# A change to a kernel

A Trainium2 kernel in raw Bass. Each change is traced through the code before it is run; then its result is given, and at the end why.

## The inputs

The reference program's inputs, by name, type and shape:

~~~text
L0_attn_a_x: float32 [16, 256, 128]
L0_attn_a_Wq: float32 [128, 128]
L0_attn_a_bq: float32 [128]
L0_attn_a_Wk: float32 [128, 128]
L0_attn_a_bk: float32 [128]
L0_attn_a_Wv: float32 [128, 128]
L0_attn_a_bv: float32 [128]
L0_attn_a_W1: float32 [128, 128]
L0_attn_a_b1: float32 [128]
L0_attn_a_W2: float32 [512, 128]
L0_attn_a_b2: float32 [512]
L0_attn_a_W3: float32 [128, 512]
L0_attn_a_b3: float32 [128]
L0_attn_b_Wq: float32 [128, 128]
L0_attn_b_bq: float32 [128]
L0_attn_b_Wk: float32 [2, 128, 128]
L0_attn_b_bk: float32 [2, 128]
L0_attn_b_Wv: float32 [2, 128, 128]
L0_attn_b_bv: float32 [2, 128]
L0_attn_b_Wo: float32 [128, 128]
L0_attn_b_bo: float32 [128]
L0_attn_b_ln_g: float32 [128]
L0_attn_b_ln_b: float32 [128]
L0_ffn_router_w: float32 [8, 128]
L0_ffn_w1: float32 [8, 512, 128]
L0_ffn_w2: float32 [8, 128, 512]
L1_attn_a_in_proj_w: float32 [512, 128]
L1_attn_a_conv_w: float32 [256, 1, 4]
L1_attn_a_x_proj_w: float32 [96, 256]
L1_attn_a_dt_proj_w: float32 [256, 64]
L1_attn_a_dt_proj_b: float32 [256]
L1_attn_a_A_log: float32 [256, 16]
L1_attn_a_D: float32 [256]
L1_attn_a_out_proj_w: float32 [128, 256]
L1_attn_b_W_qkv: float32 [128, 384]
L1_attn_b_W_proj: float32 [128, 128]
L1_attn_b_b_proj: float32 [128]
L1_attn_b_lambda_q1: float32 [4]
L1_attn_b_lambda_k1: float32 [4]
L1_attn_b_lambda_q2: float32 [4]
L1_attn_b_lambda_k2: float32 [4]
L1_attn_b_subln_w: float32 [8]
L1_ffn_Wg: float32 [128, 8]
L1_ffn_W1: float32 [8, 128, 256]
L1_ffn_W2: float32 [8, 256, 128]
L2_attn_a_W_in: float32 [512, 128]
L2_attn_a_W_x: float32 [34, 256]
L2_attn_a_W_dt: float32 [256, 1]
L2_attn_a_b_dt: float32 [256]
L2_attn_a_A_log: float32 [256, 16]
L2_attn_a_B_bias: float32 [16]
L2_attn_a_C_bias: float32 [16]
L2_attn_a_B_norm_w: float32 [16]
L2_attn_a_C_norm_w: float32 [16]
L2_attn_a_rope_freqs: float32 [8]
L2_attn_a_D: float32 [256]
L2_attn_a_W_out: float32 [128, 256]
L2_attn_b_W_Q: float32 [128, 1024]
L2_attn_b_W_K: float32 [128, 1024]
L2_attn_b_W_V: float32 [128, 1024]
L2_attn_b_gn_weight: float32 [128]
L2_attn_b_gn_bias: float32 [128]
L2_ffn_signatures_raw: float32 [64, 128]
L2_ffn_knot_values: float32 [8]
L2_ffn_temperature: float32 [1]
L2_ffn_compress_w1: float32 [128, 32]
L2_ffn_compress_b1: float32 [32]
L2_ffn_compress_w2: float32 [32, 2]
L2_ffn_compress_b2: float32 [2]
L2_ffn_spline_w1: float32 [64, 2, 16]
L2_ffn_spline_b1: float32 [64, 16]
L2_ffn_spline_w2: float32 [64, 16, 1]
L2_ffn_spline_b2: float32 [64, 1]
L2_ffn_directions: float32 [64, 128]
L2_ffn_norm_gamma: float32 [128]
L2_ffn_norm_beta: float32 [128]
L2_ffn_output_scale: float32 [1]
L3_attn_a_q_w: float32 [128, 128]
L3_attn_a_kv_w: float32 [16, 128]
L3_attn_a_proj_w: float32 [128, 128]
L3_attn_a_proj_b: float32 [128]
L3_attn_b_Wq: float32 [128, 128]
L3_attn_b_bq: float32 [128]
L3_attn_b_Wk: float32 [128, 128]
L3_attn_b_bk: float32 [128]
L3_attn_b_Wv: float32 [128, 128]
L3_attn_b_bv: float32 [128]
L3_attn_b_Wo: float32 [128, 128]
L3_attn_b_bo: float32 [128]
L3_attn_b_g1: float32 [128]
L3_attn_b_be1: float32 [128]
L3_attn_b_W1: float32 [128, 512]
L3_attn_b_b1: float32 [512]
L3_attn_b_W2: float32 [512, 128]
L3_attn_b_b2: float32 [128]
L3_attn_b_g2: float32 [128]
L3_attn_b_be2: float32 [128]
L3_ffn_router_w: float32 [8, 128]
L3_ffn_router_b: float32 [8]
L3_ffn_w1: float32 [8, 1024, 128]
L3_ffn_b1: float32 [8, 1024]
L3_ffn_w2: float32 [8, 128, 512]
L3_ffn_b2: float32 [8, 128]
~~~

## The kernel

This version passes the check below. Parts that the changes do not touch are left out, as marked.

~~~python
from contextlib import ExitStack
import numpy as np
import concourse.bass as bass
from concourse import mybir
F32 = mybir.dt.float32
BF16 = mybir.dt.bfloat16
U32 = mybir.dt.uint32
I32 = mybir.dt.int32
ALU = mybir.AluOpType
ACT = mybir.ActivationFunctionType
AX = mybir.AxisListType
P = 128
BATCH, SEQ, D = 16, 256, 128
TOKENS = BATCH * SEQ
TILES = TOKENS // P
GT = 4
GROUP = GT * P
GROUPS = TILES // GT
# ... lines 19 to 24 stand in the diff
        self.sems = []
    def __enter__(self):
        self.stack.__enter__()
        return self
    def __exit__(self, *a):
        return self.stack.__exit__(*a)
    def sb(self, name, shape, dt=F32):
        return self.stack.enter_context(self.nc.sbuf_tensor(f"{self.name}_{name}", shape, dt))
    def ps(self, name, shape, dt=F32):
        return self.stack.enter_context(self.nc.psum_tensor(f"{self.name}_{name}", shape, dt))
    def two(self, name, shape):
        return [self.sb(f"{name}{m}", shape) for m in range(2)]
    def two_ps(self, name, shape):
        return [self.ps(f"{name}{m}", shape) for m in range(2)]
    def sem(self, name):
        self.sems.append(self.stack.enter_context(self.nc.semaphore(f"{self.name}_{name}")))
        return self.sems[-1]
    def clear(self):
        for sem in self.sems:
            self.nc.gpsimd.sem_clear(sem)
    def block(self):
        self.stack.callback(self.clear)
        return self.stack.enter_context(self.nc.Block())
class Core:
    def __init__(self, nc, dram):
        self.nc, self.dram = nc, dram
        self.stack = ExitStack()
        self.bufs = {}
        self.loads_started = 0
    def keep(self, name, shape, dt=F32):
        self.bufs[name] = self.stack.enter_context(self.nc.sbuf_tensor(name, shape, dt))
        return self.bufs[name]
def flat(ap):
    return ap.rearrange("p a n -> p (a n)")
def tile(buf, t):
    return flat(buf[:, bass.ds(t, 1), :])
def load_first(nc, k):
    NT, NC = 64, 8
    NS = NC + NT
    PART = TILES // 4
    with Scope(nc, "load") as s:
# ... lines 66 to 70 left out
        def _(sp):
# ... lines 72 to 75 left out
            sp.dma_start(k.ident[:], k.dram["c_ident"]).then_inc(ident_loaded, 16)
            sp.wait_ge(ident_loaded, 16)
        @block.gpsimd
        def _(pool):
            nc.gpsimd.memset(k.PICK[:], 0.0)
# ... lines 81 to 104 left out
def load_rest(nc, k, sp):
# ... lines 106 to 112 left out
    sp.dma_start(k.rows_x[TOKENS:TOKENS + P, :], flat(k.PICK[:])[:, 0:D]).then_inc(k.rows_stored, 16)
    for h in range(2):
        for first in range(0, 24, fill_tiles):
# ... lines 116 to 133 left out
def layer_norm(nc, k, name, project=None, n_out=0, loads=(), store_rows=False):
    with Scope(nc, name) as s:
# ... lines 136 to 139 left out
        chunks = [(0, TILES)] if stats_taken else [(0, 2 * GT), (2 * GT, 4 * GT), (4 * GT, TILES)]
# ... lines 141 to 143 left out
        turned = [s.ps(f"turned{i}", [P, GROUP]) for i in range(3)]
        WIDE = 72
        proj = [s.ps(f"proj{i}", [P, 512]) for i in range(3)]
        moments, ready = s.sem("moments"), s.sem("ready")
# ... lines 148 to 165 left out
        def _(dve):
# ... lines 167 to 182 left out
            def invert(c):
                some = slice(*chunks[c])
                dve.wait_ge(ready, c + 1)
# ... lines 186 to 215 left out
            def turn(g):
                pe.wait_ge(rows_ready, g + 1)
                if g >= 3:
                    pe.wait_ge(cols_ready, g - 2)
                for j in range(GT):
                    last = nc.tensor.transpose(turned[g % 3][:, j * P:(j + 1) * P], k.XN[:, g * GT + j, :], k.ident[:])
                last.then_inc(turned_ready, 1)
# ... lines 223 to 242 left out
        def _(act):
            def root(c):
                act.wait_ge(moments, c + 1)
                nc.scalar.activation(rstd[:, slice(*chunks[c])], rstd[:, slice(*chunks[c])], ACT.Sqrt).then_inc(ready, 1)
# ... lines 247 to 252 left out
            for g in range(GROUPS):
                act.wait_ge(turned_ready, g + 1)
                nc.scalar.copy(k.XNT[:, g * GROUP:(g + 1) * GROUP], turned[g % 3][:]).then_inc(cols_ready, 1)
# ... lines 256 to 263 left out
class NormInside:
    def __init__(self, nc, k, s, turned):
        self.nc, self.k, self.turned = nc, k, turned
# ... lines 267 to 270 left out
        self.rows_ready, self.turned_up, self.cols_ready = s.sem("norm_rows_ready"), s.sem("norm_turned_up"), s.sem("norm_cols_ready")
# ... lines 272 to 299 left out
    def act_cols(self, act, first, last):
        for g in range(first, last):
            act.wait_ge(self.turned_up, g + 1)
            self.nc.scalar.copy(self.k.XNT[:, g * GROUP:(g + 1) * GROUP], self.turned[g % 2]).then_inc(self.cols_ready, 1)
    def pe_turn(self, pe, first, last):
        for g in range(first, last):
# ... lines 306 to 308 left out
            for j in range(GT):
                turned = self.nc.tensor.transpose(self.turned[g % 2][:, j * P:(j + 1) * P], self.k.XN[:, g * GT + j, :], self.k.ident[:])
            turned.then_inc(self.turned_up, 1)
# ... lines 312 to 338 left out
def softmax8(nc, k, name, top2_first, bias=None):
    with Scope(nc, name) as s:
        shifted = s.sb("shifted", [P, TILES, 8])
# ... lines 342 to 351 left out
        def _(dve):
# ... lines 353 to 360 left out
            nc.vector.tensor_tensor(shifted[:], logits, per_tile(top[:]), ALU.subtract).then_inc(shift_ready, 1)
# ... lines 362 to 377 left out
        def _(act):
            act.wait_ge(shift_ready, 1)
            nc.scalar.activation(e[:], shifted[:], ACT.Exp).then_inc(exp_ready, 1)
def sparse_experts(nc, k, name, consts, choices, up_chunks, chunks, gated=False):
# ... lines 382 to 384 left out
    NT, NG = 2 * NH, 2 * NH // per_group
    UP = up_chunks * P
    before, carry, carry8, steps, tile_no = (consts[f"c_{n}"] for n in ("before", "carry16", "carry8", "steps", "tile_no"))
    with Scope(nc, name) as s:
# ... lines 389 to 396 left out
        xin = [grouped(k.XNT[:, i * 12 * D:(i * 12 + per_group) * D]) for i in range(2)]
        yout = [grouped(flat(buf[:])[:, 0:per_group * D]) for buf in (k.LOG, k.PICK)]
        back = s.sb("back", [P, 8, D])
        xt = [s.sb(f"xt{i}", [P, P]) for i in range(3)]
        own_w1 = [s.sb(f"own_w1{i}", [P, UP]) for i in range(3)]
        W = chunks * P
        hid = [s.sb(f"hid{i}", [P, chunks, P]) for i in range(3)]
        if gated:
            biases = k.bufs["L3_ffn_b1"]
            gates_t, spread = s.sb("gates_t", [P, 2, P]), s.sb("spread", [P, HT, D])
            gates_up, gates_turned, spread_ready = s.sem("gates_up"), s.sem("gates_turned"), s.sem("spread_ready")
            bias_up, bias_added, slots_used = s.sem("bias_up"), s.sem("bias_added"), s.sem("slots_used")
            shifted_a, shifted_b, silu = ([s.sb(f"{n}{i}", [P, chunks, P]) for i in range(3)] for n in ("shifted_a", "shifted_b", "silu"))
        turned, down = s.two_ps("turned", [P, P]), s.two_ps("down", [P, D])
        up = s.two_ps("up", [P, chunks, P])
        up_b = s.two_ps("up_b", [P, chunks, P]) if gated else None
# ... lines 413 to 421 left out
        turned_up, xt_ready, w1_ready, up_ready, shifted, silu_ready, hid_ready, down_ready, y_ready, added = (s.sem(n) for n in (
# ... lines 423 to 425 left out
        w1, w2 = k.up, k.down
        def half_of(ap):
            return ap.rearrange("p (h t) -> p h t", h=2)
        def since(engine, sem, count):
            if count > 0:
                engine.wait_ge(sem, count)
        def take_w1(engine, copy, j):
            first = engine.value_load(expert_no[0:1, j:j + 1], min_val=0, max_val=7) * UP
            since(engine, up_ready, j - 2)
            copy(own_w1[j % 3][:], w1[:, bass.ds(first, UP)]).then_inc(w1_ready, 1)
# ... lines 436 to 440 left out
        def _(dve):
# ... lines 442 to 496 left out
            def take_xt(j):
                dve.wait_ge(turned_up, j + 1)
                since(dve, up_ready, j - 2)
                nc.vector.tensor_copy(xt[j % 3][:], turned[j % 2][:]).then_inc(xt_ready, 1)
            def shift(j):
                first = nc.vector.value_load(expert_no[0:1, j:j + 1], min_val=0, max_val=7) * up_chunks
                dve.wait_ge(up_ready, j + 1)
                since(dve, silu_ready, j - 2)
                for n, (to, came) in enumerate(((shifted_b, up_b), (shifted_a, up))):
                    bias = biases[:, bass.ds(first + (1 - n) * chunks, chunks)].rearrange("p (c a) -> p c a", a=1).to_broadcast([P, chunks, P])
                    nc.vector.tensor_tensor(to[j % 3][:], came[j % 2][:], bias, ALU.add).then_inc(shifted, 1)
            def gate_hid(j):
                dve.wait_ge(silu_ready, j + 1)
                since(dve, down_ready, j - 2)
                nc.vector.tensor_tensor(hid[j % 3][:], silu[j % 3][:], shifted_b[j % 3][:], ALU.mult).then_inc(hid_ready, 1)
# ... lines 512 to 522 left out
            if gated:
                for g in range(GROUPS):
                    dve.wait_ge(bias_up, g + 1)
# ... lines 526 to 544 left out
        def _(act):
            def keep_y(j):
                act.wait_ge(down_ready, j + 1)
                g, i = divmod(j, per_group)
                if i == 0 and g >= 2:
                    act.wait_ge(kept[g % 2], 16 * (g // 2))
                nc.scalar.copy(yout[g % 2][:, i, :], down[j % 2][:]).then_inc(y_ready, 1)
# ... lines 552 to 559 left out
            for j in range(NT):
                if j + 2 < NT:
                    take_w1(nc.scalar, nc.scalar.copy, j + 2)
                if gated:
                    act.wait_ge(shifted, 2 * j + 2)
                    since(act, hid_ready, j - 2)
                    nc.scalar.activation(silu[j % 3][:], shifted_a[j % 3][:], ACT.Silu).then_inc(silu_ready, 1)
                else:
                    act.wait_ge(up_ready, j + 1)
                    since(act, down_ready, j - 2)
                    nc.scalar.activation(hid[j % 3][:], up[j % 2][:], ACT.Gelu).then_inc(hid_ready, 1)
# ... lines 571 to 575 left out
        def _(pool):
# ... lines 577 to 583 left out
            for h in range(2):
                for t in range(h * HT, (h + 1) * HT):
                    for c in range(choices):
                        if h == 1:
                            since(pool, up_ready, (t - HT) * choices + c - 2)
                        nc.gpsimd.indirect_dma_start(k.slots_x[h][0:NH * P, :], bass.IndirectOffsetOnAxis(slots[:, c, t:t + 1], 0), k.XN[:, t, :], None).then_inc(sent[h], 16)
            for n in range(2 * choices * HT):
# ... lines 591 to 596 left out
                nc.gpsimd.indirect_dma_start(back[:, n % 8, :], None, k.slots_y[h][0:NH * P, :], bass.IndirectOffsetOnAxis(slots[:, c, t:t + 1], 0)).then_inc(returned[n % 8], 16)
        @block.sync
        def _(sp):
# ... lines 600 to 602 left out
            def load(g):
                h = g // (NG // 2)
                sp.wait_ge(sent[h], 16 * (sent_start + choices * HT))
                since(sp, turned_up, (g - 1) * per_group)
                half = per_group // 2
                for part in range(2):
                    some = slice(part * half, (part + 1) * half)
                    sp.dma_start(xin[g % 2][:, some, :], rows(k.slots_x, g)[:, some, :]).then_inc(landed[g % 2][part], 16)
            load(0)
            load(1)
            for g in range(NG):
                sp.wait_ge(y_ready, (g + 1) * per_group)
                sp.dma_start(rows(k.slots_y, g), yout[g % 2]).then_inc(kept[g % 2], 16)
# ... lines 616 to 618 left out
        def _(pe):
# ... lines 620 to 623 left out
            if gated:
                for h in range(2):
                    last = nc.tensor.transpose(turned[h][:], k.GATE[:, h * HT:(h + 1) * HT, :].rearrange("p t e -> p (t e)"), k.ident[:])
# ... lines 627 to 630 left out
                for g in range(GROUPS):
# ... lines 632 to 634 left out
                    nc.tensor.matmul(bias_ps[g % 4], gates_t[:, h, :], spread[:, q:q + GT, :], start=True, stop=True).then_inc(bias_up, 1)
                pe.wait_ge(bias_added, GROUPS)
            pe.wait_ge(experts_ready, 1)
            def turn(j):
                g, i = divmod(j, per_group)
                part, rest = divmod(i, per_group // 2)
                if rest == 0:
                    pe.wait_ge(landed[g % 2][part], 16 * (g // 2 + 1))
                since(pe, xt_ready, j - 1)
                nc.tensor.transpose(turned[j % 2][:], xin[g % 2][:, i, :], k.ident[:]).then_inc(turned_up, 1)
            def go_up(j):
                pe.wait_ge(xt_ready, j + 1)
                pe.wait_ge(w1_ready, j + 1)
                if gated:
                    since(pe, shifted, 2 * (j - 1))
                else:
                    since(pe, hid_ready, j - 1)
                for c in range(up_chunks):
                    out = (up, up_b)[c // chunks][j % 2]
                    last = nc.tensor.matmul(out[:, c % chunks, :], own_w1[j % 3][:, c * P:(c + 1) * P], xt[j % 3][:], start=True, stop=True)
                last.then_inc(up_ready, 1)
            def go_down(j):
                first = nc.tensor.value_load(expert_no[0:1, j:j + 1], min_val=0, max_val=7) * W
                pe.wait_ge(hid_ready, j + 1)
                since(pe, y_ready, j - 1)
                for c in range(chunks):
                    last = nc.tensor.matmul(down[j % 2][:], hid[j % 3][:, c, :], w2[:, bass.ds(first + c * D, D)], start=(c == 0), stop=(c == chunks - 1))
                last.then_inc(down_ready, 1)
# ... lines 663 to 665 left out
            for j in range(NT + 1):
# ... lines 667 to 669 left out
                    go_up(j + 1)
                if j > 0:
                    go_down(j - 1)
# ... lines 673 to 679 stand in the diff
    before, carry, steps, tile_no, pair_no, lane, tile_start, spare = (consts[f"c_{n}"] for n in (
        "before", "not_first_tile", "steps32", "tile_no71", "pair_no", "lane", "tile_start", "spare_row"))
    spare_lane, own_no = consts["c_spare_lane"], consts["c_own_no"]
    with Scope(nc, name) as s:
# ... lines 684 to 693 left out
        in_tile = [flat(k.LOG[:])[:, i * SPAN * NT:(i + 1) * SPAN * NT].bitcast(BF16).rearrange("p (v h j l) -> p v h j l", v=2, j=NT, l=2) for i in range(4)]
        raw = [k.XNT[:, 2 * SPAN * P + i * SPAN * NT // 2:2 * SPAN * P + (i + 1) * SPAN * NT // 2].bitcast(BF16).rearrange("p (h j l) -> p h j l", j=NT, l=2) for i in range(4)]
        lane2, tile_start2, pair_no16 = s.sb("lane2", [P, P, 2], BF16), s.sb("tile_start2", [P, NT, 2], BF16), s.sb("pair_no16", [P, PAIRS], BF16)
# ... lines 697 to 716 stand in the diff
        inverse = turned_ps[0][:, 0:2 * NT]
        both_values = inverse.rearrange("p (v j) -> p v j", v=2)
        finished, gates_known, weighted = s.sem("finished"), s.sem("gates_known"), s.sem("weighted")
        masked, ranked, cast, hot, lined, scaled, placed, rows_known, experts_ready = (s.sem(n) for n in (
            "masked", "ranked", "cast", "hot", "lined", "scaled", "placed", "rows_known", "experts_ready"))
        gathered, scattered = k.rows_gathered, k.rows_scattered
        moved = [k.sorted_stages * len(range(i, NT, RING)) for i in range(RING)]
        k.sorted_stages += 1
        returned = [s.sem(f"returned{i}") for i in range(TILES // PIECE)]
        turned_up, xt_ready, w1_ready, up_ready, shifted, silu_ready, hid_ready, down_ready, y_ready = (s.sem(n) for n in (
            "turned_up", "xt_ready", "w1_ready", "up_ready", "shifted", "silu_ready", "hid_ready", "down_ready", "y_ready"))
        s.sems.append(consts["landed"])
        block = s.block()
        w1, w2 = k.up, k.down
# ... lines 731 to 736 stand in the diff
            return ap[:, g * SPAN:(g + 1) * SPAN].rearrange("p (h a l) -> p h a l", a=1, l=2).to_broadcast([P, SPAN // 2, n, 2])
        def per_span(ap, n):
# ... lines 739 to 742 left out
        def _(dve):
# ... lines 744 to 803 left out
            for c in range(2):
                nc.vector.tensor_tensor(hit[:], by_token, per_tile(slot[:, c, :]), ALU.is_equal)
                dve.drain()
                nc.vector.tensor_tensor(hit[:], hit[:], k.GATE[:], ALU.mult)
# ... lines 808 to 828 stand in the diff
                nc.vector.tensor_tensor(some, some, k.XN[:, g * GT:(g + 1) * GT, :], ALU.add)
            def combine(i):
# ... lines 831 to 837 left out
                    else:
                        dve.drain()
# ... lines 840 to 850 stand in the diff
                    shift(j)
                    if 2 <= j < GROUPS + 2:
                        add_bias(j - 2)
            if gated:
# ... lines 855 to 859 left out
        def _(act):
# ... lines 861 to 864 left out
            def keep_bias(g):
                act.wait_ge(bias_up, g + 1)
# ... lines 867 to 879 stand in the diff
            nc.scalar.copy(lane2[:], twice(lane[:], P)).then_inc(cast, 1)
            nc.scalar.copy(tile_start2[:], twice(tile_start[:], NT)).then_inc(cast, 1)
            nc.scalar.copy(pair_no16[:], pair_no[:]).then_inc(cast, 1)
            nc.scalar.preload_act_table_set("silu_and_others" if gated else "gelu_and_others")
            if gated:
                act.wait_ge(gates_up, 1)
                for h in range(2):
                    last = nc.scalar.copy(gates_t[:, h, :], turned[h])
# ... lines 888 to 893 left out
            act.wait_ge(experts_ready, 1)
            take_w1(0)
# ... lines 896 to 917 stand in the diff
                h, first = divmod(i * PIECE, TILES // 2)
                for c in range(2):
                    for t in range(PIECE):
                        back = both[h][:, first + t, c, :]
                        last = nc.scalar.activation(back, back, ACT.Copy, scale=gates[:, c, i * PIECE + t:i * PIECE + t + 1])
                    last.then_inc(weighted, 1)
# ... lines 924 to 934 stand in the diff
                nc.gpsimd.tensor_tensor(spread[:],
                                        k.bufs["L3_ffn_b2"][:].rearrange("p (a d) -> p a d", a=1).to_broadcast([P, TILES // 2, D]),
# ... lines 937 to 940 left out
            for j in range(NT):
                gather(j)
                if j == LAG:
                    pool.wait_ge(rows_known, 2)
                if j >= LAG:
                    scatter(j - LAG)
            for j in range(NT - LAG, NT):
                scatter(j)
        @block.sync
        def _(sp):
            for i in range(RING):
                sp.wait_ge(scattered[i], 16 * (moved[i] + len(range(i, NT, RING))))
# ... lines 953 to 962 left out
        def _(pe):
            def add_up(g):
                if g >= 4:
                    pe.wait_ge(bias_kept, g - 3)
                h, q = divmod(g * GT, TILES // 2)
                nc.tensor.matmul(bias_ps[g % 4], gates_t[:, h, :], spread[:, q:q + GT, :], start=True, stop=True).then_inc(bias_up, 1)
# ... lines 969 to 973 left out
            if gated:
                for h in range(2):
                    last = nc.tensor.transpose(turned[h], k.GATE[:, h * 16:(h + 1) * 16, :].rearrange("p t e -> p (t e)"), k.ident[:])
# ... lines 977 to 988 left out
            if gated:
                for g in range(EARLY, GROUPS):
# ... lines 991 to 1028 stand in the diff
              ("c_pair_no", [P, 2 * TILES]), ("c_own_no", [P, 1]), ("c_lane", [P, P]), ("c_tile_start", [P, 71]), ("c_spare_row", [P, 71]), ("c_spare_lane", [P, 1])]
    bufs = {n: s.sb(n, shape) for n, shape in shapes}
    bufs["landed"], bufs["loads"] = landed, 16 * len(shapes)
# ... lines 1032 to 1044 left out
def l3_ffn(nc, k, name):
    with Scope(nc, name) as s:
# ... lines 1047 to 1049 left out
        sorted_experts(nc, k, name + "_ffn", consts, 8, 4, gated=True)
def claim_by_capacity(nc, k, name):
    cap = TOKENS // 8
    BITS = 30
    with Scope(nc, name) as s:
        before, carry, weight = s.sb("before", [P, P]), s.sb("carry", [P, 8 * TILES]), s.sb("weight", [P, 8, TILES])
# ... lines 1056 to 1058 left out
        turned, same, lines = s.sb("turned", [P, 256]), s.sb("same", [P, P]), s.sb("lines", [8, P])
# ... lines 1060 to 1062 left out
        totals, total = s.ps("totals", [P, 4]), s.ps("total", [P, 8])
        turned_ps, floors_ps = s.ps("turned_ps", [P, 256]), s.ps("floors_ps", [P, 8])
        ties_before, ties_tile = s.ps("ties_before", [P, 8 * TILES]), s.ps("ties_tile", [P, 8 * TILES])
        loaded, counted, totalled = s.sem("loaded"), s.sem("counted"), s.sem("totalled")
        tied, ranked = s.sem("tied"), s.sem("ranked")
        turned_up, lined, floored = (s.sem(n) for n in ("turned_up", "lined", "floored"))
# ... lines 1069 to 1082 left out
        def _(dve):
# ... lines 1084 to 1088 left out
            dve.wait_ge(turned_up, 1)
            nc.vector.tensor_copy(turned[:], turned_ps[:])
            dve.drain()
            for n in range(BITS // 2):
                nc.vector.tensor_tensor(cand[:], best[:].bitcast(U32).to_broadcast([P, 4]), bits[:, n, :], ALU.bitwise_or)
                dve.drain()
                for j in range(1, 4):
                    last = nc.vector.tensor_scalar(reach[:, j - 1, :], turned[:], cand[:, j:j + 1].bitcast(F32), None, ALU.is_ge, ALU.add, accum_out=counts[:, j:j + 1])
# ... lines 1097 to 1150 left out
        def _(pe):
            for h in range(2):
                last = nc.tensor.transpose(turned_ps[:, h * P:(h + 1) * P], k.GATE[:, h * 16:(h + 1) * 16, :].rearrange("p t e -> p (t e)"), k.ident[:])
            last.then_inc(turned_up, 1)
# ... lines 1155 to 1159 left out
            nc.tensor.transpose(floors_ps[:], lines[:], k.ident[0:8, 0:8]).then_inc(floored, 1)
# ... lines 1161 to 1181 left out
def l0_attn_a(nc, k, name):
    PAIRS = BATCH // 2
    with Scope(nc, name) as s:
# ... lines 1185 to 1201 left out
        rooted, unit, turned, qk_ready = s.sem("rooted"), s.sem("unit"), s.sem("turned"), s.sem("qk_ready")
        scored, exped, summed, mixed = s.sem("scored"), s.sem("exped"), s.sem("summed"), s.sem("mixed")
        h1_up, h1_ready, h2_up, h2_ready = s.sem("h1_up"), s.sem("h1_ready"), s.sem("h2_up"), s.sem("h2_ready")
        y_ready, added = s.sem("y_ready"), s.sem("added")
# ... lines 1206 to 1211 left out
        def since(engine, sem, count):
            if not isinstance(count, int) or count > 0:
                engine.wait_ge(sem, count)
# ... lines 1215 to 1218 left out
        def _(pe):
# ... lines 1220 to 1225 left out
            def turn(u, m):
                pe.wait_ge(unit, u + 1)
                for i in range(2):
                    for t in range(TPB):
                        last = nc.tensor.transpose(qkt_ps[m][:, i, t * P:(t + 1) * P], qkv[m][:, t, i * D:(i + 1) * D], k.ident[:])
                last.then_inc(turned, 1)
# ... lines 1232 to 1256 left out
            def third_layer(u, m):
# ... lines 1258 to 1262 left out
                last.then_inc(y_ready, 1)
# ... lines 1264 to 1292 left out
        def _(act):
            def keep_x(u, m):
                nc.scalar.copy(xg[m][:], k.XNT[:, bass.ds(u * SEQ, SEQ)]).then_inc(xg_ready, 1)
# ... lines 1296 to 1298 left out
            def keep_qk(u, m):
                act.wait_ge(turned, u + 1)
# ... lines 1301 to 1304 left out
            def first_relu(u, m):
                act.wait_ge(h1_up, u + 1)
                nc.scalar.activation(h1[m][:], h1_ps[m], ACT.Relu, bias=w["L0a_b1"][:]).then_inc(h1_ready, 1)
            def second_relu(u, m):
                for j in range(4):
                    if j % 2 == 0:
                        act.wait_ge(h2_up, u * 2 + (j // 2 + 1))
                    nc.scalar.activation(h2[m][:, j, :], h2_ps[:, j, :], ACT.Relu, bias=w["L0a_b2"][:, j:j + 1]).then_inc(h2_ready, 1)
# ... lines 1313 to 1335 left out
        def _(dve):
# ... lines 1337 to 1359 left out
            def add_out(u, m):
                dve.wait_ge(y_ready, u + 1)
# ... lines 1362 to 1381 left out
def l0_attn_b(nc, k, name):
# ... lines 1383 to 1385 left out
    with Scope(nc, name) as s:
# ... lines 1387 to 1408 left out
        turned_o, ont_ready, y_ready, done = s.sem("turned_o"), s.sem("ont_ready"), s.sem("y_ready"), s.sem("done")
# ... lines 1410 to 1415 left out
        def since(engine, sem, count):
            if not isinstance(count, int) or count > 0:
                engine.wait_ge(sem, count)
# ... lines 1419 to 1427 left out
        def _(pe):
            def project(u, m):
                pe.wait_ge(xg_ready, u + 1)
                since(pe, biased, u)
                for t in range(TPB):
                    xt = xg[m][:, t * P:(t + 1) * P]
# ... lines 1434 to 1448 left out
            def project_out(u, m):
# ... lines 1450 to 1454 left out
                last.then_inc(y_ready, 1)
# ... lines 1456 to 1484 left out
        def _(act):
            def keep_x(u, m):
                nc.scalar.copy(xg[m][:], k.XNT[:, bass.ds(u * SEQ, SEQ)]).then_inc(xg_ready, 1)
# ... lines 1488 to 1496 left out
            def keep_out(u, m):
                act.wait_ge(turned_o, u + 1)
                nc.scalar.activation(ont[m][:], turned_o_ps[m], ACT.Identity, bias=w["L0b_be"][:], scale=w["L0b_g"][:]).then_inc(ont_ready, 1)
# ... lines 1500 to 1517 left out
        def _(dve):
# ... lines 1519 to 1555 left out
            def add_out(u, m):
                dve.wait_ge(y_ready, u + 1)
# ... lines 1558 to 1586 left out
def l3_attn_b(nc, k, name):
    HD, CH = 8, 4
    PAIRS = BATCH // 2
    with Scope(nc, name) as s:
# ... lines 1591 to 1602 left out
        rows, at, hid = s.two("rows", [P, TPB, D]), s.two("at", [P, SEQ]), s.two("hid", [P, CH, SEQ])
# ... lines 1604 to 1615 left out
        hid_up, hid_ready, y2_ready = s.sem("hid_up"), s.sem("hid_ready"), s.sem("y2_ready")
# ... lines 1617 to 1622 left out
        def since(engine, sem, count):
            if not isinstance(count, int) or count > 0:
                engine.wait_ge(sem, count)
# ... lines 1626 to 1635 left out
        def _(pe):
# ... lines 1637 to 1668 left out
            def go_down(u, m):
                for j in range(CH):
                    pe.wait_ge(hid_ready, u * CH + (j + 1))
                    for t in range(TPB):
                        last = nc.tensor.matmul(y_ps[m][:, t, :], hid[m][:, j, t * P:(t + 1) * P], w["L3b_w2"][:, j * D:(j + 1) * D],
                                                start=False, stop=(j == CH - 1), skip_group_check=True)
                last.then_inc(y2_ready, 1)
# ... lines 1676 to 1715 left out
        def _(act):
            def keep_x(u, m):
                nc.scalar.copy(xg[m][:], k.XNT[:, bass.ds(u * SEQ, SEQ)]).then_inc(xg_ready, 1)
# ... lines 1719 to 1838 left out
def l3_attn_a(nc, k, name):
# ... lines 1840 to 1843 left out
    with Scope(nc, name) as s:
# ... lines 1845 to 1857 left out
        act_keys, dve_keys, scored, shifted = s.sem("act_keys"), s.sem("dve_keys"), s.sem("scored"), s.sem("shifted")
        exped, turned, pt_ready, o_up, o_ready = s.sem("exped"), s.sem("turned"), s.sem("pt_ready"), s.sem("o_up"), s.sem("o_ready")
# ... lines 1860 to 1872 left out
        def since(engine, sem, count):
            if not isinstance(count, int) or count > 0:
                engine.wait_ge(sem, count)
# ... lines 1876 to 2052 left out
        self.split_ready, self.y_ready = s.sem("split_ready"), s.sem("y_ready")
# ... lines 2054 to 2083 left out
    def pe_state(self, pe, g, par, n, first, last_group, between, begun=False):
# ... lines 2085 to 2165 left out
    R, TAPS = 64, 4
# ... lines 2167 to 2189 left out
        def since(engine, sem, count):
            if count > 0:
                engine.wait_ge(sem, count)
# ... lines 2193 to 2443 left out
def l2_attn_a(nc, k, name):
# ... lines 2445 to 2451 left out
    with Scope(nc, name) as s:
# ... lines 2453 to 2482 left out
        mean_up, root_ready, v_ready, turned, vt_ready = (s.sem(n) for n in ("mean_up", "root_ready", "v_ready", "turned", "vt_ready"))
# ... lines 2484 to 2489 left out
        def since(engine, sem, count):
            if count > 0:
                engine.wait_ge(sem, count)
# ... lines 2493 to 2904 left out
        def since(engine, sem, count):
            if count > 0:
                engine.wait_ge(sem, count)
# ... lines 2908 to 3076 left out
            def turn(n):
                by_cosine(n)
                by_sine(n, 0)
                by_sine(n, 1).then_inc(turn_read, 1)
                add_turned(n)
# ... lines 3082 to 3110 left out
def l2_ffn(nc, k, name):
    NT, NC, KN = 64, 8, 8
# ... lines 3113 to 3118 left out
    with Scope(nc, name) as s:
# ... lines 3120 to 3132 left out
        hid = s.sb("hid", [CH + 1, TOKENS])
# ... lines 3134 to 3140 left out
        turned, rows = s.two_ps("turned", [P, 512]), s.two_ps("rows", [P, GT, SEQ])
        comp_ps = s.ps("comp_ps", [P, 512])
        temp_ready, over_ready, over_used, scores_ready = s.sem("temp_ready"), s.sem("over_ready"), s.sem("over_used"), s.sem("scores_ready")
        ones_set, table_ready, hid_up, hid_ready = s.sem("ones_set"), s.sem("table_ready"), s.sem("hid_up"), s.sem("hid_ready")
        comp_up, comp_ready, picked, turned_up, pt_ready = s.sem("comp_up"), s.sem("comp_ready"), s.sem("picked"), s.sem("turned_up"), s.sem("pt_ready")
# ... lines 3146 to 3152 left out
        def since(engine, sem, count):
            if count > 0:
                engine.wait_ge(sem, count)
# ... lines 3156 to 3165 left out
            def turn(g):
                pe.wait_ge(hid_ready, GROUPS)
                pe.wait_ge(picked, 1 + g // (GROUPS // 2))
                since(pe, pt_ready, g - 1)
                for u in range(UNITS):
                    first = g * GT + u * TPB
                    last = nc.tensor.transpose(turned[g % 2][:, u * P:(u + 1) * P], k.PICK[:, first:first + TPB, :].rearrange("p t n -> p (t n)"), k.ident[:])
                last.then_inc(turned_up, 1)
# ... lines 3174 to 3370 left out
def l1_attn_b(nc, k, name):
    H, HD, VD, VC = 16, 4, 8, 32
    UNITS, RING, ROWS, NG = 2 * BATCH, 4, 36, 4
# ... lines 3374 to 3378 left out
    with Scope(nc, name) as s:
# ... lines 3380 to 3412 left out
        o_up, mixed_ready, turned, num_ready = s.sem("o_up"), s.sem("mixed_ready"), s.sem("turned"), s.sem("num_ready")
# ... lines 3414 to 3416 left out
        def since(engine, sem, count):
            if not isinstance(count, int) or count > 0:
                engine.wait_ge(sem, count)
# ... lines 3420 to 3480 left out
        def _(pe):
# ... lines 3482 to 3530 left out
            def turn_mixed(turn, n, c):
# ... lines 3532 to 3534 left out
                last.then_inc(turned, 1)
# ... lines 3536 to 3620 left out
        def _(act):
            act.wait_ge(consts_ready, 1)
            nc.scalar.activation(lam[:], lam[:], ACT.Exp).then_inc(exped, 1)
            for c, (g, x) in enumerate(PREP):
                act.wait_ge(proj_up, c + 1)
                nc.scalar.copy(hi[c], flat(m_ps[c % 3][:])).then_inc(hi_ready, 1)
                if x == 1:
                    act.wait_ge(v_up, g + 1)
                    nc.scalar.copy(v[:, g * GT:(g + 1) * GT, :].rearrange("p t d -> p (t d)"), flat(s_ps[g % 3][:])).then_inc(v_kept, 1)
# ... lines 3630 to 3635 left out
            def keep_num(turn, n, c):
                act.wait_ge(turned, (turn * RING + n) * NG + (c + 1))
# ... lines 3638 to 3680 left out
        def _(pool):
# ... lines 3682 to 3687 left out
            def spread_v(b, par):
                nc.gpsimd.tensor_copy(vx[par][:, :, :, 0:VD], v[:, bass.ds(b * TPB, TPB), :].rearrange("p t (h d) -> p t h d", d=VD)).then_inc(vx_ready, 1)
# ... lines 3690 to 3740 left out
        def _(dve):
# ... lines 3742 to 3762 left out
            for c in range(len(PREP)):
                dve.wait_ge(hi_ready, c + 1)
                since(dve, lo_ready, c - 1)
                nc.vector.tensor_tensor(rest[c % 2], flat(m_ps[c % 3][:]), hi[c], ALU.subtract).then_inc(rest_ready, 1)
# ... lines 3767 to 3806 left out
def layouts(inp):
# ... lines 3808 to 3882 left out
    turned, passed = np.r_[0:64:2, 128:192:2, 1:64:2, 129:192:2], np.r_[64:128, 192:256]
# ... lines 3884 to 3936 left out
def build(nc, dram, out, plan):
    k = Core(nc, dram)
    with k.stack:
# ... lines 3940 to 3943 left out
        k.PICK = k.keep("PICK", [P, TILES, 64])
# ... lines 3945 to 3948 left out
        k.stats = flat(k.LOG[:])[:, 64 * TILES:70 * TILES].rearrange("p (t s) -> p t s", s=6)
        k.stats_taken = False
        k.KEEP = flat(k.PICK[:])[:, 56 * TILES:].rearrange("p (t e) -> p t e", e=8)
        k.ident = k.keep("c_ident", [P, P])
        k.up = k.keep("up", [P, max(dram[f"L{i}_ffn_w1"].shape[1] for i in (0, 1, 3))])
        k.down = k.keep("down", [P, max(dram[f"L{i}_ffn_w2"].shape[1] for i in (0, 1, 3))])
# ... lines 3955 to 3961 stand in the diff
        k.rows_sent, k.rows_returned = ([k.stack.enter_context(nc.semaphore(f"rows_{x}{i}")) for i in range(n)] for x, n in (("sent", 2), ("returned", 8)))
        k.slots_filled, k.fills = k.stack.enter_context(nc.semaphore("slots_filled")), 0
        k.weights_landed = k.stack.enter_context(nc.semaphore("weights_landed"))
        k.resident = []
        k.resident_landed, k.stored = (k.stack.enter_context(nc.semaphore(n)) for n in ("resident_landed", "stored"))
# ... lines 3967 to 3976 left out
        for n, step in enumerate(plan):
# ... lines 3978 to 3998 left out
~~~

## The check

Each version is built for the chip and then run in the instruction-level simulator with its race detector on. The run must end, and the outputs must be finite and agree with the reference within bounds. A version can fail by a data race, a semaphore race, a deadlock, NaN or inf, wrong values, a read of memory that it has not written, or a refusal by the build. The simulator fills memory that was never written with NaN and refuses most reads of bytes that still belong to an earlier tile. The race detector takes semaphore waits and drains, with what follows from them, as order. Queue order serves between TensorE's matmuls and transposes, except in the row-tile case below; on another engine it does not order a compute instruction's write after an earlier compute instruction's read, whatever the distance. It also counts as data races, when nothing orders them, two engines on one PSUM bank and 32-partition quadrant, reads included; two matmuls from different row tiles of one tiling mode into one bank and quadrant; and two Pool instructions in which different Q7 cores both read or both write the same 16 partitions, the cores being counted from each operand's start partition. A wait on an engine's compute instruction covers its earlier compute instructions. Most reads of SBUF or PSUM bytes last written under another tensor's name are refused, padding included.

## Change 1, to the kernel above

~~~diff
--- before.py
+++ after.py
@@ -19,6 +19,7 @@
 BPG = GROUP // SEQ
 TPB = SEQ // P
 LN_EPS = 1e-5
+ROWS_RING = 14
 class Scope:
     def __init__(self, nc, name):
         self.nc, self.name, self.stack = nc, name, ExitStack()
@@ -673,7 +674,10 @@
 def sorted_experts(nc, k, name, consts, up_chunks, chunks, gated=False):
     NT = 2 * TILES + 7
     PAIRS, SPAN = 2 * TILES, 8
-    RING, LAG = 12, 10
+    RING, LAG = ROWS_RING, ROWS_RING - 2
+    HELD, UPS = 6, 2 if gated else 4
+    LEAD, DOWN_LAG = 4, 2
+    DUOS = -(-NT // 2)
     PIECE = 4
     STEP_OF_128 = 1.5 * 2.0 ** 30
     UP, W = up_chunks * P, chunks * P
@@ -697,20 +701,22 @@
         before16, ones16 = s.sb("before16", [P, P], BF16), s.sb("ones16", [P, P], BF16)
         xin = [k.XNT[:, i * D:(i + 1) * D] for i in range(RING)]
         yout = [flat(k.PICK[:])[:, i * D:(i + 1) * D] for i in range(RING)]
+        yout2 = [flat(k.PICK[:])[:, i * 2 * D:(i + 1) * 2 * D] for i in range(RING // 2)]
         both = [buf.rearrange("p (t c d) -> p t c d", c=2, d=D) for buf in (flat(k.XN[:]), k.XNT[:])]
-        xt = [s.sb(f"xt{i}", [P, P]) for i in range(3)]
-        own_w1 = [s.sb(f"own_w1{i}", [P, UP]) for i in range(3)]
-        hid = [s.sb(f"hid{i}", [P, chunks, P]) for i in range(3)]
+        xt2 = [s.sb(f"xt{i}", [P, 2 * P]) for i in range(HELD // 2)]
+        xt = [xt2[i // 2][:, i % 2 * P:(i % 2 + 1) * P] for i in range(HELD)]
+        own_w1 = [s.sb(f"own_w1{i}", [P, UP]) for i in range(HELD)]
+        hid = [s.sb(f"hid{i}", [P, chunks, P]) for i in range(HELD)]
         if gated:
             biases = k.bufs["L3_ffn_b1"]
             EARLY = 3
             gates_t, spread = s.sb("gates_t", [P, 2, P]), s.sb("spread", [P, TILES // 2, D])
             gates_up, gates_turned, spread_ready = s.sem("gates_up"), s.sem("gates_turned"), s.sem("spread_ready")
-            bias_up, bias_kept = s.sem("bias_up"), s.sem("bias_kept")
+            bias_up, bias_kept, up_a_ready = s.sem("bias_up"), s.sem("bias_kept"), s.sem("up_a_ready")
             shifted_a, shifted_b, silu = ([s.sb(f"{n}{i}", [P, chunks, P]) for i in range(3)] for n in ("shifted_a", "shifted_b", "silu"))
         turned_ps, down = s.two_ps("turned", [P, 2 * P]), s.two_ps("down", [P, 2 * P])
         turned = [b[:, 0:P] for b in turned_ps]
-        up = s.two_ps("up", [P, chunks, P])
+        up = [s.ps(f"up{i}", [P, chunks, P]) for i in range(UPS)]
         up_b = s.two_ps("up_b", [P, chunks, P]) if gated else None
         bias_ps = [flat(b[:]).rearrange("p (t d) -> p t d", d=D) for b in up + up_b] if gated else None
         before_ps, tile_ps = down[0][:], down[1][:]
@@ -731,6 +737,8 @@
         def since(engine, sem, count):
             if count > 0:
                 engine.wait_ge(sem, count)
+        def duo(n):
+            return min(2, NT - 2 * n)
         def per_tile(ap):
             return ap.rearrange("p (t a) -> p t a", a=1).to_broadcast([P, TILES, 8])
         def per_pair(ap, g, n):
@@ -808,21 +816,22 @@
                 dve.drain()
                 nc.vector.tensor_reduce(gates[:, c, :], hit[:], AX.X, ALU.add).then_inc(gates_known, 1)
                 dve.drain()
-            def take_xt(j):
-                dve.wait_ge(turned_up, j + 1)
-                since(dve, up_ready, j - 2)
-                nc.vector.tensor_copy(xt[j % 3][:], turned[j % 2]).then_inc(xt_ready, 1)
+            def take_xt(n):
+                dve.wait_ge(turned_up, n + 1)
+                since(dve, up_ready, 2 * n - HELD + 2)
+                nc.vector.tensor_copy(xt2[n % 3][:, 0:duo(n) * P], turned_ps[n % 2][:, 0:duo(n) * P]).then_inc(xt_ready, 1)
             def shift(j):
                 first = nc.vector.value_load(expert_no[0:1, j:j + 1], min_val=0, max_val=7) * up_chunks
-                dve.wait_ge(up_ready, j + 1)
                 since(dve, silu_ready, j - 2)
-                for n, (to, came) in enumerate(((shifted_b, up_b), (shifted_a, up))):
-                    bias = biases[:, bass.ds(first + (1 - n) * chunks, chunks)].rearrange("p (c a) -> p c a", a=1).to_broadcast([P, chunks, P])
+                for n, (to, came, ready) in enumerate(((shifted_a, up, up_a_ready), (shifted_b, up_b, up_ready))):
+                    dve.wait_ge(ready, j + 1)
+                    bias = biases[:, bass.ds(first + n * chunks, chunks)].rearrange("p (c a) -> p c a", a=1).to_broadcast([P, chunks, P])
                     nc.vector.tensor_tensor(to[j % 3][:], came[j % 2][:], bias, ALU.add).then_inc(shifted, 1)
             def gate_hid(j):
                 dve.wait_ge(silu_ready, j + 1)
-                since(dve, down_ready, j - 2)
-                nc.vector.tensor_tensor(hid[j % 3][:], silu[j % 3][:], shifted_b[j % 3][:], ALU.mult).then_inc(hid_ready, 1)
+                dve.wait_ge(shifted, 2 * j + 2)
+                since(dve, down_ready, j - HELD + 1)
+                nc.vector.tensor_tensor(hid[j % HELD][:], silu[j % 3][:], shifted_b[j % 3][:], ALU.mult).then_inc(hid_ready, 1)
             def add_bias(g):
                 dve.wait_ge(bias_kept, g + 1)
                 some = k.X[:, g * GT:(g + 1) * GT, :]
@@ -840,11 +849,11 @@
                 if k.out is None:
                     for t in range(i * PIECE, (i + 1) * PIECE):
                         nc.vector.bn_stats(k.stats[:, t, :], k.X[:, t, :])
-            take_xt(0)
-            take_xt(1)
+            for n in range(LEAD // 2):
+                take_xt(n)
             for j in range(NT):
-                if j + 2 < NT:
-                    take_xt(j + 2)
+                if j % 2 == 1 and j + LEAD - 1 < NT:
+                    take_xt((j + LEAD - 1) // 2)
                 if gated:
                     if j > 0:
                         gate_hid(j - 1)
@@ -867,13 +876,14 @@
                 nc.scalar.copy(k.XN[:, g * GT:(g + 1) * GT, :], bias_ps[g % 4]).then_inc(bias_kept, 1)
             def take_w1(j):
                 first = nc.scalar.value_load(expert_no[0:1, j:j + 1], min_val=0, max_val=7) * UP
-                since(act, up_ready, j - 2)
-                nc.scalar.copy(own_w1[j % 3][:], w1[:, bass.ds(first, UP)]).then_inc(w1_ready, 1)
-            def keep_y(j):
-                act.wait_ge(down_ready, j + 1)
-                if j >= RING:
-                    act.wait_ge(scattered[j % RING], 16 * (moved[j % RING] + j // RING))
-                nc.scalar.copy(yout[j % RING], down[j % 2][:, 0:D]).then_inc(y_ready, 1)
+                since(act, up_ready, j - HELD + 1)
+                nc.scalar.copy(own_w1[j % HELD][:], w1[:, bass.ds(first, UP)]).then_inc(w1_ready, 1)
+            def keep_y(n):
+                act.wait_ge(down_ready, 2 * n + duo(n))
+                for j in range(2 * n, 2 * n + duo(n)):
+                    if j >= RING:
+                        act.wait_ge(scattered[j % RING], 16 * (moved[j % RING] + j // RING))
+                nc.scalar.copy(yout2[n % (RING // 2)][:, 0:duo(n) * D], down[n % 2][:, 0:duo(n) * D]).then_inc(y_ready, 1)
             act.wait_ge(consts["landed"], consts["loads"])
             nc.scalar.copy(ones16[:], k.ones[:]).then_inc(cast, 1)
             nc.scalar.copy(before16[:], before[:]).then_inc(cast, 1)
@@ -896,22 +906,23 @@
             if gated:
                 for g in range(EARLY, GROUPS):
                     keep_bias(g)
-            take_w1(1)
+            for j in range(1, LEAD):
+                take_w1(j)
             for j in range(NT):
-                if j + 2 < NT:
-                    take_w1(j + 2)
+                if j + LEAD < NT:
+                    take_w1(j + LEAD)
                 if gated:
-                    act.wait_ge(shifted, 2 * j + 2)
+                    act.wait_ge(shifted, 2 * j + 1)
                     since(act, hid_ready, j - 2)
                     nc.scalar.activation(silu[j % 3][:], shifted_a[j % 3][:], ACT.Silu).then_inc(silu_ready, 1)
                 else:
                     act.wait_ge(up_ready, j + 1)
-                    since(act, down_ready, j - 2)
-                    nc.scalar.activation(hid[j % 3][:], up[j % 2][:], ACT.Gelu).then_inc(hid_ready, 1)
-                if j > 1:
-                    keep_y(j - 2)
-            keep_y(NT - 2)
-            keep_y(NT - 1)
+                    since(act, down_ready, j - HELD + 1)
+                    nc.scalar.activation(hid[j % HELD][:], up[j % UPS][:], ACT.Gelu).then_inc(hid_ready, 1)
+                if j % 2 == 0 and j >= DOWN_LAG + 2:
+                    keep_y((j - DOWN_LAG - 2) // 2)
+            for n in range((NT - DOWN_LAG - 1) // 2, DUOS):
+                keep_y(n)
             act.wait_ge(gates_known, 2)
             for i in range(TILES // PIECE):
                 act.wait_ge(returned[i], 16)
@@ -924,11 +935,11 @@
         @block.gpsimd
         def _(pool):
             def gather(j):
-                since(pool, turned_up, j - RING + 1)
+                since(pool, turned_up, (j - RING) // 2 + 1)
                 nc.gpsimd.indirect_dma_start(xin[j % RING], None, k.rows_x[:, :],
                                              bass.IndirectOffsetOnAxis(from_row[:, j:j + 1], 0)).then_inc(gathered[j % RING], 16)
             def scatter(j):
-                pool.wait_ge(y_ready, j + 1)
+                pool.wait_ge(y_ready, j // 2 + 1)
                 nc.gpsimd.indirect_dma_start(k.rows_y[:, :], bass.IndirectOffsetOnAxis(to_row[:, j:j + 1], 0),
                                              yout[j % RING], None).then_inc(scattered[j % RING], 16)
             if gated:
@@ -991,38 +1002,43 @@
                     add_up(g)
                 pe.wait_ge(bias_kept, GROUPS)
             pe.wait_ge(experts_ready, 1)
-            def turn(j):
-                pe.wait_ge(gathered[j % RING], 16 * (moved[j % RING] + j // RING + 1))
-                since(pe, xt_ready, j - 1)
-                nc.tensor.transpose(turned[j % 2], xin[j % RING], k.ident[:]).then_inc(turned_up, 1)
+            def turn(n):
+                since(pe, xt_ready, n - 1)
+                for i in range(duo(n)):
+                    j = 2 * n + i
+                    pe.wait_ge(gathered[j % RING], 16 * (moved[j % RING] + j // RING + 1))
+                    last = nc.tensor.transpose(turned_ps[n % 2][:, i * P:(i + 1) * P], xin[j % RING], k.ident[:])
+                last.then_inc(turned_up, 1)
             def go_up(j):
-                pe.wait_ge(xt_ready, j + 1)
+                pe.wait_ge(xt_ready, j // 2 + 1)
                 pe.wait_ge(w1_ready, j + 1)
-                if gated:
-                    since(pe, shifted, 2 * (j - 1))
-                else:
-                    since(pe, hid_ready, j - 1)
+                if not gated:
+                    since(pe, hid_ready, j - UPS + 1)
                 for c in range(up_chunks):
-                    out = (up, up_b)[c // chunks][j % 2]
-                    last = nc.tensor.matmul(out[:, c % chunks, :], own_w1[j % 3][:, c * P:(c + 1) * P], xt[j % 3][:], start=True, stop=True)
+                    if gated and c % chunks == 0 and j >= 2:
+                        pe.wait_ge(shifted, 2 * (j - 2) + 1 + c // chunks)
+                    out = (up, up_b)[c // chunks][j % UPS]
+                    last = nc.tensor.matmul(out[:, c % chunks, :], own_w1[j % HELD][:, c * P:(c + 1) * P], xt[j % HELD], start=True, stop=True)
+                    if gated and c == chunks - 1:
+                        last.then_inc(up_a_ready, 1)
                 last.then_inc(up_ready, 1)
             def go_down(j):
                 first = nc.tensor.value_load(expert_no[0:1, j:j + 1], min_val=0, max_val=7) * W
                 pe.wait_ge(hid_ready, j + 1)
-                since(pe, y_ready, j - 1)
+                since(pe, y_ready, j // 2 - 1)
                 for c in range(chunks):
-                    last = nc.tensor.matmul(down[j % 2][:, 0:D], hid[j % 3][:, c, :], w2[:, bass.ds(first + c * D, D)], start=(c == 0), stop=(c == chunks - 1))
+                    last = nc.tensor.matmul(down[j // 2 % 2][:, j % 2 * D:(j % 2 + 1) * D], hid[j % HELD][:, c, :], w2[:, bass.ds(first + c * D, D)], start=(c == 0), stop=(c == chunks - 1))
                 last.then_inc(down_ready, 1)
-            turn(0)
-            turn(1)
+            for n in range(LEAD // 2):
+                turn(n)
             go_up(0)
-            for j in range(NT + 1):
-                if j + 2 < NT:
-                    turn(j + 2)
+            for j in range(NT + DOWN_LAG):
+                if j % 2 == 0 and j + LEAD < NT:
+                    turn((j + LEAD) // 2)
                 if j + 1 < NT:
                     go_up(j + 1)
-                if j > 0:
-                    go_down(j - 1)
+                if j >= DOWN_LAG:
+                    go_down(j - DOWN_LAG)
 def sorted_consts(nc, k, s):
     landed = s.sem("consts_landed")
     shapes = [("c_before", [P, P]), ("c_not_first_tile", [P, 8 * TILES]), ("c_steps32", [P, TILES]), ("c_tile_no71", [P, 71]),
@@ -3955,7 +3971,7 @@
         k.slots_x, k.slots_y = ([nc.dram_tensor(f"slots_{x}{h}", (24 * P, D), F32, kind="Internal").ap() for h in range(2)] for x in "xy")
         k.rows_x = nc.dram_tensor("rows_x", (TOKENS + P, D), F32, kind="Internal").ap()
         k.rows_y = nc.dram_tensor("rows_y", (2 * TOKENS + 71 * P * 2, D), F32, kind="Internal").ap()
-        k.rows_gathered, k.rows_scattered = ([k.stack.enter_context(nc.semaphore(f"rows_{x}{i}")) for i in range(12)] for x in ("gathered", "scattered"))
+        k.rows_gathered, k.rows_scattered = ([k.stack.enter_context(nc.semaphore(f"rows_{x}{i}")) for i in range(ROWS_RING)] for x in ("gathered", "scattered"))
         k.sorted_stages = 0
         k.rows_stored, k.stores = k.stack.enter_context(nc.semaphore("rows_stored")), 1
         k.rows_moved = 0
~~~

### Trace

1. The hunks, in order.
- `ROWS_RING = 14`, with `RING, LAG = ROWS_RING, ROWS_RING - 2`: a ring of 14 and a scatter lag of 12, formerly 12 and 10. Added: HELD=6, UPS (2 gated, 4 not), LEAD=4, DOWN_LAG=2, DUOS=36 (NT=71).
- Buffers: `yout2` over PICK, `xt2` as three pairs, six `own_w1`, six `hid`, semaphore `up_a_ready`, and `up` with UPS banks.
- `duo(n)`: 2, or 1 for n=35.
- DVE: paired `take_xt`, `shift` with a before b, `gate_hid` with a wait on `shifted`, new prologue and cadence.
- ACT: `take_w1`, paired `keep_y`, new silu wait, new loop.
- Pool: thresholds of `gather` and `scatter`.
- - PE: paired `turn`, a split `go_up`, `go_down` into halves of the `down` tiles, new loop.
- Core: ROWS_RING semaphores for each of gathered and scattered.

2. Do the wider views stay in bounds? PICK is 32·64 = 2048 floats wide. `yout` ends at 14·128 = 1792, and KEEP starts at 56·32 = 1792, so they touch without overlapping. `yout2` ends at 7·256 = 1792. `xin` ends at XNT column 1792, and `raw` starts at 2·8·128 = 2048. Whatever else uses columns 1536..1791 of XNT or PICK would stand in lines 684-693 or 697ff, part of which is left out, so nothing can be charged there.

3. PSUM: the ungated form now has turned 2, down 2 and up 4, which is eight banks at most, the same as gated with up 2 and up_b 2. With chunks=4, one `up` is 4·128·4 = 2 KiB, one bank. `bias_ps` still has four entries, since UPS is 2 when gated.

4. SBUF grows when gated by 3·512 B (xt), 3·4 KiB (own_w1) and 3·2 KiB (hid): 19.5 KiB. The total cannot be formed from the printed lines. This remains a residual risk of a refusal.

5. Ring semaphores. Is `moved` still coherent? `len(range(i, 71, 14))` is 6 for i=0 and 5 for the others, the same in `moved`, in `turn` and in the final wait of `sp`. The lists have 14 members. Each slot has one DMA at a time: gather 14 waits turned_up (14-14)//2+1 = 1, and turn(0) itself waited for gather 0. Gather 15 waits 1, gather 16 waits 2, gather 70 waits 29 (duo 28 holds rows 56 and 57; slot 0 last held row 56). The counts are exact.

6. Transposes and xt. `turn(n)` waits xt_ready n-1, so take_xt(n-2) has emptied `turned_ps[n % 2]`; turn(2) waits 1. `take_xt(n)` waits up_ready 2n-4, covering go_up(2n-6) and go_up(2n-5), the last users of xt2[n%3]. `xt[j % HELD]` lies in pair (j%6)//2 = (j//2)%3, matching. Only the last transpose increments, and a wait on it covers the first. Trips: PE calls turn(0), turn(1), then even j from 0 to 66 gives 2..35; DVE odd j from 1 to 67 gives 2..35. The last duo has width 128 on both sides. A transpose's PSUM output is legal, and DVE copies fp32 out.

7. Weights: `since(act, up_ready, j - HELD + 1)`: take_w1(6) waits 1, the use of slot 0 by go_up(0). The prologue takes 0..3 and the loop 4..70.

8. Down and y. go_down(4) waits y_ready 1, which is keep_y(0) leaving down[0]; go_down(5) also waits 1. Does the start flag of an odd tile spoil the even half? The Trainium skill's PSUM page says that first_mm clears bits over the bank, not data. The even group is closed by then, so its sum stays. keep_y(n) waits for down_ready of both halves, so PE does not write a bank while ACT reads it. At n=7, `yout2[0]` waits scattered[0] and scattered[1] by one round, and scatter(0) and scatter(1) wait y_ready 1. The loop gives n=0..33 at j=4..70, the tail range(34, 36) gives 34 and 35. keep_y(35) waits 71, and scatter(70) waits 36. The counts balance.

9. Gated up banks. `up_a_ready` rises at c=3 and `up_ready` at c=7, on different matmuls. shift raises `shifted` to 2j+1 after a and 2j+2 after b. At c=0 go_up(j) waits 2(j-2)+1, the read of up[j%2]; at c=4 it waits 2(j-2)+2, the read of up_b[j%2]. For j<2 the earlier user is bias_ps, closed by `pe.wait_ge(bias_kept, GROUPS)`. The bias slices keep a at first and b at first+chunks, as the old (1-n) did.

10. shifted_b[j%3] is written by DVE in shift(j) and read by DVE in gate_hid(j-3): what orders the write after the read? Queue order does not count. Formerly PE's go_up(j) stood after go_down(j-3), which waited for gate_hid(j-3). With DOWN_LAG=2, the last go_down ahead of go_up(j) is go_down(j-4), so that chain now reaches only gate_hid(j-4). ACT's chain: gate_hid(j-1) waits silu_ready j, and silu(j-1) waited hid_ready j-3, again gate_hid(j-4). Through `hid_ready` alone, both fall one short. The added `dve.wait_ge(shifted, 2 * j + 2)` inside gate_hid(j-1) has value 2j, the end of shift(j-1). A wait on an engine's compute instruction covers its earlier compute instructions, and gate_hid(j-2) and gate_hid(j-3) were issued before shift(j-1). So shift(j) may write shifted_b. The same wait gives gate_hid its read of b, which silu_ready alone no longer promises.

11. Other gated slots: shifted_a[j%3] waits silu_ready j-2, which is silu(j-3). silu[j%3] waits hid_ready j-2, which is gate_hid(j-3). hid[j%6] waits down_ready j-5, which is go_down(j-6). Ungated: go_up(j) waits hid_ready j-3, freeing up[j%4] from Gelu j-4; Gelu has the same hid wait. Where the last gate_hid(70) is called stands in left-out lines 855-859.

12. Deadlock? Early: PE at iteration 0 turns duo 2 and goes up 1; DVE trip 1 takes duo 2, needing up_ready 0. At iteration 3 go_up(4) needs xt_ready 3, which that provides. Gated go_up(4) needs shifted 5 and 6, from shift(2), which needs gate_hid(1), silu(1) and shifted 3: all earlier. Middle: go_down(20) at PE iteration 22 needs y_ready 9, keep_y(8) at ACT j=20, which needs down_ready 18 (PE iteration 19) and scattered rows 2 and 3. Pool issues scatter(3) after gather(15), needing turned_up 1. PE's turn(12) at iteration 20 needs gathers 24 and 25; ahead of gather(25) stands scatter(12), needing y_ready 7, keep_y(6) at ACT j=16, down_ready 14 at PE iteration 15. Each dependence points backward. End: go_down(70) runs at iteration 72, needing y_ready 34, keep_y(33) at ACT j=70, down_ready 68 at iteration 69. It closes.

13. Weighing: no printed line leaves an access unordered, a count wrong or a cycle. The riskiest access is the DVE rewrite of shifted_b under the longer down lag; `dve.wait_ge(shifted, 2 * j + 2)` closes it. What remains is SBUF space and unseen users of the widened ring columns. The forecast is a pass.

Verdict before the run: it passes the check (chance of passing: 80 in 100).

### Result

The version passed the check. It also gave the right result on a Trainium2 chip.

## Why change 1 passed

A near version failed with a data race:

~~~text
RaceCondition: Single-core race (core 0)
READ(s13_l3_ffn_ffn_shifted_b0) without proper synchronization with prior op WRITE(s13_l3_ffn_ffn_shifted_b0) which is DVE instruction #5045, but this READ is only synchronized with DVE instructions through #5044.
Prior Instruction I-43449 : DVE TensorTensor out=[dt.float32@s13_l3_ffn_ffn_shifted_b0_set:[[512, 128], [1, 512]]] in=[dt.float32@s13_l3_ffn_ffn_up_b0_set:[[512, 128], [1, 512]], dt.float32@L3_ffn_b1_set:R[DVE_tmp_43454][[64, 128], [1, 4], [0, 128]]] op=AluOpType.add  update:S[s13_l3_ffn_ffn_shifted]++1
[cut]
~~~

From that version to this one:

~~~diff
--- before.py
+++ after.py
@@ -830,4 +830,5 @@
             def gate_hid(j):
                 dve.wait_ge(silu_ready, j + 1)
+                dve.wait_ge(shifted, 2 * j + 2)
                 since(dve, down_ready, j - HELD + 1)
                 nc.vector.tensor_tensor(hid[j % HELD][:], silu[j % 3][:], shifted_b[j % 3][:], ALU.mult).then_inc(hid_ready, 1)
~~~

The easiest place to break was the read of `shifted_b` in `gate_hid`. The change makes `shift` write `shifted_a` first and lowers the ACT wait from `2 * j + 2` to `act.wait_ge(shifted, 2 * j + 1)`. Silu therefore starts after the first add alone, and `silu_ready` no longer says that the second add has finished. In the version before the change, the ACT wait for both adds carried that order to `gate_hid`.

`dve.wait_ge(shifted, 2 * j + 2)` restores it. For j=0, `silu_ready` 1 implies `shifted` 1, while the b add raises it to 2.

The near version differs by this line alone. Its message names the prior write as the TensorTensor add from `up_b0` into `shifted_b0`, DVE #5045, with the read covered only through #5044. The reader is likely the multiply in `gate_hid`, and #5044 likely the add into `shifted_a`.

The message shows the rule: a read on DVE needs a wait or a drain that covers an earlier DVE write. The Trainium skill's VectorE page says of the chip that a semaphore, one intervening DVE op or `NEURON_RT_DBG_FORCE_STRICT_ORDERING=1` each removes the stale read of a same-engine read-after-write. What the near version does on a chip was not run.

The trace in hindsight. The deciding sentence is in step 10: the same wait gives `gate_hid` its read of b, "which silu_ready alone no longer promises". Step 13 ranks the rewrite of `shifted_b` first, yet the near version failed on the read. The rewrite has another order too: at c=4 `go_up(j)` waits for `shifted` 2j-2, the end of `shift(j-2)`, issued after `gate_hid(j-3)`; `shift(j)` then waits for that `go_up`. The result settles the doubts on SBUF space (step 4), on unseen users of the ring columns (step 2) and on the last `gate_hid` (step 11), all of which rested on left-out lines.

To carry over. When a consumer's wait is lowered so that it starts after the first of two writes, check every later reader that took its order on the second write through that consumer, on the writing engine too.
